# A change to a kernel

A Trainium2 kernel in Tile for eight cores. Each change is traced through the code before it is run; then its result is given, and at the end why.

## The reference

~~~python
import numpy as np
import jax
import jax.numpy as jnp
def _softmax(x, axis=-1):
    return jax.nn.softmax(x, axis=axis)
def _gelu(x):
    return jax.nn.gelu(x, approximate=True)
def _silu(x):
    return jax.nn.silu(x)
def _sigmoid(x):
    return jax.nn.sigmoid(x)
def _layernorm(x, axis=-1, eps=1e-05):
    m = jnp.mean(x, axis=axis, keepdims=True)
    v = jnp.var(x, axis=axis, keepdims=True)
    return (x - m) / jnp.sqrt(v + eps)
def _scatter_add(tgt, idx, src, axis=0):
    return tgt.at[idx].add(src)
def _segment_sum(src, seg, n):
    return jax.ops.segment_sum(src, seg, n)
kernel_name = 'mk_xattn_seq_d1_seqx_r2_879c67'
def setup_float32(seed: int=0):
    np.random.seed(seed)
    _w = jnp.asarray
    def _rec_inputs():
        import jax
        import jax.numpy as jnp
        _rk = jax.random.key(0)
        x = 7.22e-05 + 1 * jax.random.normal(jax.random.fold_in(_rk, 1), (32, 256, 1024), jnp.float32)
        _lenS = 256 - jax.random.randint(jax.random.fold_in(_rk, 7), (32,), 0, max(1, 256 // 4) + 1, jnp.int32)
        _lenS2 = 256 - jax.random.randint(jax.random.fold_in(_rk, 8), (32,), 0, max(1, 256 // 4) + 1, jnp.int32)
        _ctx_2048P = jax.random.normal(jax.random.fold_in(_rk, 11), (32, 16, 1024), jnp.float32)
        _ctx_2048c = jax.random.dirichlet(jax.random.fold_in(_rk, 511), 0.3 * jnp.ones((16,), jnp.float32), (32, 256))
        _ctx_2048t = jnp.einsum('bsk,bkd->bsd', _ctx_2048c, _ctx_2048P)
        _ctx_2048t = _ctx_2048t * jax.lax.rsqrt(jnp.mean(jnp.square(_ctx_2048t)) + 1e-12) * 0.953939
        ctx_2048 = 4.13588e-05 + 0.999923 * (_ctx_2048t + 0.3 * jax.random.normal(jax.random.fold_in(_rk, 611), (32, 256, 1024), jnp.float32))
        return (x, ctx_2048)
    x, ctx_2048 = _rec_inputs()
    def _L0_xattn_setup():
        import jax, jax.numpy as jnp
        import numpy as np
        B, C, N = (8, 256, 1024)
        key = jax.random.key(0)
        ks = jax.random.split(key, 7)
        s = 1.0 / np.sqrt(C)
        return {'x': jax.random.normal(ks[0], (B, C, N), dtype=jnp.float32), 'y': jax.random.normal(ks[1], (B, C, N), dtype=jnp.float32), 'w_qk': jax.random.normal(ks[2], (C, C), dtype=jnp.float32) * s, 'w_v': jax.random.normal(ks[3], (C, C), dtype=jnp.float32) * s, 'b_v': jax.random.normal(ks[4], (C,), dtype=jnp.float32) * s, 'w_t': jax.random.normal(ks[5], (C, C), dtype=jnp.float32) * s, 'b_t': jax.random.normal(ks[6], (C,), dtype=jnp.float32) * s}
    _L0_xattn_all = _L0_xattn_setup()
    _L0_xattn_in = {k: v for k, v in _L0_xattn_all.items() if k in ('w_qk', 'w_v', 'b_v', 'w_t', 'b_t')}
    del _L0_xattn_all
    return {'x': x, 'ctx_2048': ctx_2048, 'L0_xattn_w_qk': _L0_xattn_in['w_qk'], 'L0_xattn_w_v': _L0_xattn_in['w_v'], 'L0_xattn_b_v': _L0_xattn_in['b_v'], 'L0_xattn_w_t': _L0_xattn_in['w_t'], 'L0_xattn_b_t': _L0_xattn_in['b_t']}
def reference_float32(x, ctx_2048, L0_xattn_w_qk, L0_xattn_w_v, L0_xattn_b_v, L0_xattn_w_t, L0_xattn_b_t):
    import jax
    import jax.numpy as jnp
    def _L0_xattn_ref(x, y, w_qk, w_v, b_v, w_t, b_t):
        import jax, jax.numpy as jnp
        import numpy as np
        B, C, N = (8, 256, 1024)
        x_q = jnp.einsum('oc,bcn->bno', w_qk, y)
        x_k = jnp.einsum('oc,bcn->bon', w_qk, x)
        x_v = jnp.einsum('oc,bcn->bon', w_v, x) + b_v[None, :, None]
        energy = jnp.einsum('bnc,bcm->bnm', x_q, x_k)
        attention = jax.nn.softmax(energy, axis=-1)
        attention = attention / (1e-07 + attention.sum(axis=1, keepdims=True))
        x_r = jnp.einsum('bcn,bnm->bcm', x_v, attention)
        x_r = jax.nn.relu(jnp.einsum('oc,bcn->bon', w_t, x - x_r) + b_t[None, :, None])
        return x + x_r
    x = _L0_xattn_ref(x, ctx_2048, L0_xattn_w_qk, L0_xattn_w_v, L0_xattn_b_v, L0_xattn_w_t, L0_xattn_b_t)
    return x
_drawn_inputs = setup_float32
def setup_float32(seed=0):
    import zlib
    import numpy as np
    out = dict(_drawn_inputs(seed))
    spreads = {}
    factors = {}
    for name, (base, spread) in spreads.items():
        noise = np.random.default_rng([zlib.crc32(name.encode()), seed]).standard_normal(out[name].shape)
        drawn = base * np.exp(spread * noise) if base else spread * noise
        out[name] = jnp.asarray(drawn.astype(out[name].dtype))
    for name, factor in factors.items():
        out[name] = (out[name] * factor).astype(out[name].dtype)
    return out
def setup_inputs():
    return {k: jnp.asarray(v).astype(jnp.bfloat16) for k, v in setup_float32(0).items()}
def reference(**inputs):
    out = reference_float32(**{k: v.astype(jnp.float32) for k, v in inputs.items()})
    return jax.tree.map(lambda v: v.astype(jnp.bfloat16), out)
~~~

## The kernel

This version passes the check below.

~~~python
import concourse.bass as bass
from concourse import mybir
from concourse.libnrt import (
    PhysicalAddress,
    get_dma_mask_from_physical,
    logical_to_physical_core_id,
)
from concourse.masks import make_identity
BF = mybir.dt.bfloat16
F32 = mybir.dt.float32
ALU = mybir.AluOpType
ACTF = mybir.ActivationFunctionType
ENG = mybir.EngineType
AX = mybir.AxisListType
NB = 4
DRAM_B = 1
NQ = 4
QW = 256
VP = 264
N_ARMS = 128
N_WARM = 4
def input_shard_spec():
    s = (("core_a", "core_b", "hbm"), None, None)
    return {"x": s, "ctx_2048": s}
def _route(arm, r):
    base = arm.logical - arm.logical % 8
    me = logical_to_physical_core_id(arm.logical, arm.node_id_4, trn_type="TRN2")
    to = logical_to_physical_core_id(base + r, arm.node_id_4, trn_type="TRN2")
    pa = PhysicalAddress.from_phys(to, node_id=arm.node_id_4)
    return pa, get_dma_mask_from_physical(me, to)
def kernel(tc, ins, outs):
    nc = tc.nc
    x, y = ins["x"], ins["ctx_2048"]
    w_qk, w_v, b_v = ins["L0_xattn_w_qk"], ins["L0_xattn_w_v"], ins["L0_xattn_b_v"]
    w_t, b_t = ins["L0_xattn_w_t"], ins["L0_xattn_b_t"]
    out = outs[0]
    with (
        tc.tile_pool(name="const", bufs=1) as cp,
        tc.tile_pool(name="big", bufs=1) as bp,
        tc.tile_pool(name="kxp", bufs=2) as kxp,
        tc.tile_pool(name="ep", bufs=18) as ep,
        tc.tile_pool(name="vp", bufs=2) as vp,
        tc.tile_pool(name="zp", bufs=6) as zp,
        tc.tile_pool(name="st", bufs=8) as st,
        tc.tile_pool(name="pe", bufs=3, space=bass.MemoryType.PSUM) as pe,
        tc.tile_pool(name="pz", bufs=1, space=bass.MemoryType.PSUM) as pz,
        tc.tile_pool(name="pm", bufs=1, space=bass.MemoryType.PSUM) as pm,
        tc.tile_pool(name="dram", bufs=1, space=bass.MemoryType.DRAM) as dp,
    ):
        land = {}
        for b in range(NB):
            for q in range(NQ):
                if b < DRAM_B:
                    land[b, q] = dp.tile([128, 7, 2, QW], BF, name=f"land{b}_{q}")
                else:
                    land[b, q] = bp.tile([128, 7, 2, QW], BF, name=f"land{b}_{q}")
        wqk = cp.tile([128, 2, 256], BF, name="wqk")
        wv = cp.tile([128, 2, 256], BF, name="wv")
        wt = cp.tile([128, 2, 256], BF, name="wt")
        bv = cp.tile([128, 2], BF, name="bv")
        btb = cp.tile([128, 256], BF, name="btb")
        xs = [bp.tile([128, 2, 1024], BF, name=f"xs{b}") for b in range(NB)]
        ys = [bp.tile([128, 2, 1024], BF, name=f"ys{b}") for b in range(NB)]
        xv = [x[b].rearrange("(k p) m -> p k m", p=128) for b in range(NB)]
        yv = [y[b].rearrange("(k p) m -> p k m", p=128) for b in range(NB)]
        nc.sync.dma_start(out=wqk[:], in_=w_qk.rearrange("(k p) c -> p k c", p=128))
        for h in range(2):
            nc.scalar.dma_start(out=xs[0][:, :, h * 512:(h + 1) * 512], in_=xv[0][:, :, h * 512:(h + 1) * 512])
        for h in range(2):
            nc.sync.dma_start(out=ys[0][:, :, h * 512:(h + 1) * 512], in_=yv[0][:, :, h * 512:(h + 1) * 512])
        for t, w in ((wt, w_t), (wv, w_v)):
            nc.sync.dma_start(out=t[:], in_=w.rearrange("(k p) c -> p k c", p=128))
        with nc.allow_non_contiguous_dma(reason="256 bias elements"):
            nc.sync.dma_start(out=bv[:], in_=b_v.rearrange("(k p) -> p k", p=128))
        nc.sync.dma_start(out=btb[:], in_=b_t.rearrange("(o c) -> o c", o=1).to_broadcast([128, 256]))
        for b in range(1, NB):
            nc.sync.dma_start(out=xs[b][:], in_=xv[b])
            nc.sync.dma_start(out=ys[b][:], in_=yv[b])
        ident = cp.tile([128, 128], BF, name="ident")
        make_identity(nc, ident[:])
        warm = cp.tile([128, 512], BF, name="warm")
        tiny = cp.tile([128, 1], F32, name="tiny")
        negI = cp.tile([128, 128], BF, name="negI")
        bvb = cp.tile([128, 2, 128], BF, name="bvb")
        G = cp.tile([128, 2, 256], BF, name="G")
        wtT = cp.tile([128, 2, 256], BF, name="wtT")
        UT = cp.tile([128, 2, 256], BF, name="UT")
        ubn = cp.tile([128, 256], F32, name="ubn")
        cub = cp.tile([128, 256], F32, name="cub")
        kx, E, rs, vs, zt, res = {}, {}, {}, {}, {}, {}
        late = []
        def flush():
            for fn in late:
                fn()
            late.clear()
        def project_k(b, ct, h, p):
            for k in range(2):
                nc.tensor.matmul(p, lhsT=G[:, k, ct * 128:(ct + 1) * 128],
                                 rhs=xs[b][:, k, h * 512:(h + 1) * 512], start=k == 0, stop=k == 1)
        def energy(b, i):
            e = pe.tile([128, 1024], F32, name="e")
            for h in range(2):
                for k in range(2):
                    nc.tensor.matmul(e[:, h * 512:(h + 1) * 512], lhsT=ys[b][:, k, i * 128:(i + 1) * 128],
                                     rhs=kx[b][:, k, h * 512:(h + 1) * 512], start=k == 0, stop=k == 1)
            return e
        def softmax(b, i, e):
            nm = st.tile([128, 1], F32, name="nm")
            nc.vector.tensor_reduce(nm[:], e[:], axis=AX.X, op=ALU.max, negate=True)
            et = ep.tile([128, 1024], BF, name="E")
            s = st.tile([128, 1], F32, name="s")
            nc.scalar.activation(et[:], e[:], ACTF.Exp, bias=nm[:], accum_out=s[:])
            E[b, i] = et
            rs[b, i] = s
        def row_weight(b, i):
            if i == 0:
                vs[b] = vp.tile([128, 8, VP], BF, name="vs")
            r = st.tile([128, 1], F32, name="r")
            nc.vector.reciprocal(r[:], rs[b, i][:])
            nc.vector.tensor_copy(vs[b][:, i, 256:257], r[:])
            rs[b, i] = r
        def project_v(b, i, p):
            for k in range(2):
                nc.tensor.matmul(p, lhsT=xs[b][:, k, i * 128:(i + 1) * 128], rhs=UT[:, k],
                                 start=k == 0, stop=k == 1)
            return lambda: nc.scalar.activation(vs[b][:, i, 0:256], p, ACTF.Copy, scale=rs[b, i][:])
        def attend(b, i):
            if b < NB - 1:
                z = pz.tile([128, 257], F32, name="z")
            else:
                z = pe.tile([128, 1024], F32, name="e")
            for n in range(8):
                nc.tensor.matmul(z[:, 0:257], lhsT=E[b, n][:, i * 128:(i + 1) * 128], rhs=vs[b][:, n, 0:257],
                                 start=n == 0, stop=n == 7)
            c = st.tile([128, 1], F32, name="c")
            nc.vector.tensor_scalar_add(c[:], z[:, 256:257], 1e-7)
            rc = st.tile([128, 1], F32, name="rc")
            nc.vector.reciprocal(rc[:], c[:])
            d = st.tile([128, 256], F32, name="d")
            nc.vector.scalar_tensor_tensor(out=d[:], in0=ubn[:], scalar=rc[:], in1=cub[:],
                                           op0=ALU.mult, op1=ALU.add)
            t = zp.tile([128, 256], BF, name="zt")
            nc.vector.scalar_tensor_tensor(out=t[:], in0=z[:, 0:256], scalar=rc[:], in1=d[:],
                                           op0=ALU.mult, op1=ALU.add)
            zt[b, i] = t
        def final(b, q):
            f = pm.tile([128, 2, QW], F32, name="mm")
            ms = slice(q * QW, (q + 1) * QW)
            for ot in range(2):
                osl = slice(ot * 128, (ot + 1) * 128)
                for k in range(2):
                    nc.tensor.matmul(f[:, ot], lhsT=wtT[:, k, osl], rhs=xs[b][:, k, ms],
                                     start=k == 0, stop=False)
                for j in range(2):
                    nc.tensor.matmul(f[:, ot, j * 128:(j + 1) * 128], lhsT=zt[b, 2 * q + j][:, osl],
                                     rhs=negI[:], start=False, stop=j == 1)
            res[b, q] = bp.tile([128, 2, QW], BF, name=f"res{b}_{q}")
            late.append(lambda: nc.vector.scalar_tensor_tensor(
                out=res[b, q][:], in0=f[:], scalar=0.0, in1=xs[b][:, :, ms], op0=ALU.max, op1=ALU.add))
        with tc.manual_schedule(engines={ENG.PE, ENG.DVE, ENG.Activation}):
            nc.vector.memset(warm[:], 0.0)
            nc.scalar.activation(tiny[:], warm[:, 0:1], ACTF.Exp)
            nc.vector.tensor_scalar_mul(negI[:], ident[:], -1.0)
            wp = pe.tile([128, 1024], F32, name="e")
            for _ in range(N_WARM):
                nc.tensor.matmul(wp[:, 0:512], lhsT=warm[:, 0:128], rhs=warm[:], start=True, stop=True)
            g0 = pm.tile([128, 256], F32, name="mm")
            g1 = pz.tile([128, 256], F32, name="z")
            for ct, g in enumerate((g0, g1)):
                for k in range(2):
                    nc.tensor.matmul(g[:], lhsT=wqk[:, k, ct * 128:(ct + 1) * 128], rhs=wqk[:, k],
                                     start=k == 0, stop=k == 1)
            nc.scalar.copy(G[:, 0], g0[:])
            nc.vector.tensor_copy(G[:, 1], g1[:])
            kx[0] = kxp.tile([128, 2, 1024], BF, name="kx")
            for h in range(2):
                p = pe.tile([128, 2, 512], F32, name="e")
                hs = slice(h * 512, (h + 1) * 512)
                for ct in range(2):
                    project_k(0, ct, h, p[:, ct])
                nc.scalar.copy(kx[0][:, 0, hs], p[:, 0])
                nc.vector.tensor_copy(kx[0][:, 1, hs], p[:, 1])
            for s in range(8 * NB + 11):
                b, i = divmod(s, 8)
                if b < NB:
                    e = energy(b, i)
                if s == 0:
                    tp = pz.tile([128, 2, 2, 128], BF, name="z")
                    for k in range(2):
                        for c in range(2):
                            nc.tensor.transpose(tp[:, c, k], wt[:, k, c * 128:(c + 1) * 128], ident[:])
                if s == 1:
                    u = pm.tile([128, 2, 256], F32, name="mm")
                    for ct in range(2):
                        for k in range(2):
                            nc.tensor.matmul(u[:, ct], lhsT=wv[:, k, ct * 128:(ct + 1) * 128], rhs=wtT[:, k],
                                             start=k == 0, stop=k == 1)
                    nc.scalar.copy(UT[:], u[:])
                    ub = pz.tile([128, 256], F32, name="z")
                    for k in range(2):
                        nc.tensor.matmul(ub[:], lhsT=bvb[:, k], rhs=wtT[:, k], start=k == 0, stop=k == 1)
                lag = 2 if s < 8 else 1
                flush()
                if 1 <= s <= 8 * NB:
                    row_weight(*divmod(s - 1, 8))
                if lag <= s <= 8 * NB:
                    vn = [s - lag] if s != 8 else [s - 2, s - 1]
                    for v, pool in zip(vn, (pm, pz)):
                        p = pool.tile([128, 256], F32, name="mm" if pool is pm else "z")
                        project_v(v // 8, v % 8, p[:])()
                if b < NB:
                    softmax(b, i, e)
                if s == 0:
                    nc.vector.tensor_copy(wtT[:], tp[:].rearrange("p a b c -> p a (b c)"))
                    for k in range(2):
                        nc.vector.tensor_copy(bvb[:, k], bv[:, k:k + 1].to_broadcast([128, 128]))
                if s == 1:
                    nc.vector.tensor_scalar_mul(ubn[:], ub[:], -1e-7)
                    nc.vector.tensor_tensor(out=cub[:], in0=ub[:], in1=btb[:], op=ALU.subtract)
                if s >= 9 and s - 9 < 8 * NB:
                    attend(*divmod(s - 9, 8))
                part = (i - 3 if b == 0 else i / 2) if b + 1 < NB else -1
                if part in (0, 1, 2, 3):
                    ct, h = int(part) % 2, int(part) // 2
                    if part == 0:
                        kx[b + 1] = kxp.tile([128, 2, 1024], BF, name="kx")
                    if b == 0:
                        p = pz.tile([128, 512], F32, name="z")
                        cp_ = nc.vector.tensor_copy
                    else:
                        p = pm.tile([128, 512], F32, name="mm")
                        cp_ = nc.scalar.copy
                    project_k(b + 1, ct, h, p[:])
                    late.append(lambda o=kx[b + 1][:, ct, h * 512:(h + 1) * 512], p=p, cp_=cp_: cp_(o, p[:]))
                q = s - 9 - 1
                if q >= 0 and q % 2 == 1 and q < 8 * NB:
                    final(q // 8, (q % 8) // 2)
            flush()
        chunks = [(b, q) for b in range(NB) for q in range(NQ)]
        allands = [land[c][:] for c in chunks]
        dst = out.rearrange("(r b) (k p) m -> b p r k m", b=NB, p=128)
        with tc.collective(replica_groups=[list(range(8))], shared_outs=allands, sems=len(chunks)) as cc:
            for arm in tc.SwitchCoreId([ENG.Pool, ENG.SP], n=N_ARMS):
                me = arm.logical % 8
                if me:
                    pa, mask = _route(arm, 0)
                    for j, (b, q) in enumerate(chunks):
                        cc.remote_dma(land[b, q][:, me - 1], res[b, q][:],
                                      remote_sem=cc.sems[j], pid=pa.pnc,
                                      routing_id=pa.rid, dma_engine_mask=mask)
                else:
                    cc.wait_entry_barrier(synchronizes=allands)
                    inc = 0
                    for r in range(1, 8):
                        base = arm.logical
                        me_p = logical_to_physical_core_id(base + r, arm.node_id_4, trn_type="TRN2")
                        to_p = logical_to_physical_core_id(base, arm.node_id_4, trn_type="TRN2")
                        inc += bin(get_dma_mask_from_physical(me_p, to_p)).count("1")
                    for j, (b, q) in enumerate(chunks):
                        ms = slice(q * QW, (q + 1) * QW)
                        nc.sync.dma_start(out=dst[b, :, 0, :, ms], in_=res[b, q][:])
                        cc.wait_inc(cc.sems[j], inc, acquire=[land[b, q][:]])
                        for k in range(2):
                            nc.sync.dma_start(out=dst[b, :, 1:8, k, ms], in_=land[b, q][:, :, k])
~~~

## The check

Each version is built for the chip and then run in the instruction-level simulator with its race detector on. The run must end, and the outputs must be finite and agree with the reference within bounds. A version can fail by a data race, a semaphore race, a deadlock, NaN or inf, wrong values, a read of memory that it has not written, or a refusal by the build. The simulator fills memory that was never written with NaN and refuses most reads of bytes that still belong to an earlier tile. Tile gives a tile its slot at its first write; tiles of one tag take their slots in the order in which the code first writes them, while other ready work may be reordered; a deadlock over slots is found when the kernel is built.

## Change 1, to the kernel above

~~~diff
--- before.py
+++ after.py
@@ -85,7 +85,7 @@
         G = cp.tile([128, 2, 256], BF, name="G")
         wtT = cp.tile([128, 2, 256], BF, name="wtT")
         UT = cp.tile([128, 2, 256], BF, name="UT")
-        ubn = cp.tile([128, 256], F32, name="ubn")
+        eps_row = cp.tile([128, 257], F32, name="eps_row")
         cub = cp.tile([128, 256], F32, name="cub")
         kx, E, rs, vs, zt, res = {}, {}, {}, {}, {}, {}
         late = []
@@ -102,7 +102,7 @@
             for h in range(2):
                 for k in range(2):
                     nc.tensor.matmul(e[:, h * 512:(h + 1) * 512], lhsT=ys[b][:, k, i * 128:(i + 1) * 128],
-                                     rhs=kx[b][:, k, h * 512:(h + 1) * 512], start=k == 0, stop=k == 1)
+                                     rhs=kx[b, k, h][:], start=k == 0, stop=k == 1)
             return e
         def softmax(b, i, e):
             nm = st.tile([128, 1], F32, name="nm")
@@ -124,23 +124,23 @@
                 nc.tensor.matmul(p, lhsT=xs[b][:, k, i * 128:(i + 1) * 128], rhs=UT[:, k],
                                  start=k == 0, stop=k == 1)
             return lambda: nc.scalar.activation(vs[b][:, i, 0:256], p, ACTF.Copy, scale=rs[b, i][:])
-        def attend(b, i):
+        def attend_banks(b, first):
             if b < NB - 1:
                 z = pz.tile([128, 257], F32, name="z")
             else:
                 z = pe.tile([128, 1024], F32, name="e")
+            if first:
+                nc.tensor.matmul(z[:, 0:257], lhsT=warm[:, 0:128], rhs=warm[:, 0:257], start=True, stop=True)
+            nc.scalar.copy(z[:, 0:257], eps_row[:])
+            return z
+        def attend(b, i, z):
             for n in range(8):
                 nc.tensor.matmul(z[:, 0:257], lhsT=E[b, n][:, i * 128:(i + 1) * 128], rhs=vs[b][:, n, 0:257],
-                                 start=n == 0, stop=n == 7)
-            c = st.tile([128, 1], F32, name="c")
-            nc.vector.tensor_scalar_add(c[:], z[:, 256:257], 1e-7)
+                                 start=False, stop=n == 7, skip_group_check=True)
             rc = st.tile([128, 1], F32, name="rc")
-            nc.vector.reciprocal(rc[:], c[:])
-            d = st.tile([128, 256], F32, name="d")
-            nc.vector.scalar_tensor_tensor(out=d[:], in0=ubn[:], scalar=rc[:], in1=cub[:],
-                                           op0=ALU.mult, op1=ALU.add)
+            nc.vector.reciprocal(rc[:], z[:, 256:257])
             t = zp.tile([128, 256], BF, name="zt")
-            nc.vector.scalar_tensor_tensor(out=t[:], in0=z[:, 0:256], scalar=rc[:], in1=d[:],
+            nc.vector.scalar_tensor_tensor(out=t[:], in0=z[:, 0:256], scalar=rc[:], in1=cub[:],
                                            op0=ALU.mult, op1=ALU.add)
             zt[b, i] = t
         def final(b, q):
@@ -159,6 +159,7 @@
                 out=res[b, q][:], in0=f[:], scalar=0.0, in1=xs[b][:, :, ms], op0=ALU.max, op1=ALU.add))
         with tc.manual_schedule(engines={ENG.PE, ENG.DVE, ENG.Activation}):
             nc.vector.memset(warm[:], 0.0)
+            nc.vector.memset(eps_row[:, 256:257], 1e-7)
             nc.scalar.activation(tiny[:], warm[:, 0:1], ACTF.Exp)
             nc.vector.tensor_scalar_mul(negI[:], ident[:], -1.0)
             wp = pe.tile([128, 1024], F32, name="e")
@@ -172,14 +173,15 @@
                                      start=k == 0, stop=k == 1)
             nc.scalar.copy(G[:, 0], g0[:])
             nc.vector.tensor_copy(G[:, 1], g1[:])
-            kx[0] = kxp.tile([128, 2, 1024], BF, name="kx")
             for h in range(2):
-                p = pe.tile([128, 2, 512], F32, name="e")
-                hs = slice(h * 512, (h + 1) * 512)
                 for ct in range(2):
-                    project_k(0, ct, h, p[:, ct])
-                nc.scalar.copy(kx[0][:, 0, hs], p[:, 0])
-                nc.vector.tensor_copy(kx[0][:, 1, hs], p[:, 1])
+                    if h == 0:
+                        p = pe.tile([128, 1024], F32, name="e")
+                    else:
+                        p = (pm, pz)[ct].tile([128, 512], F32, name=("mm", "z")[ct])
+                    project_k(0, ct, h, p[:, 0:512])
+                    kx[0, ct, h] = kxp.tile([128, 512], BF, name=f"kx{ct}{h}")
+                    (nc.vector.tensor_copy if ct else nc.scalar.copy)(kx[0, ct, h][:], p[:, 0:512])
             for s in range(8 * NB + 11):
                 b, i = divmod(s, 8)
                 if b < NB:
@@ -201,7 +203,10 @@
                         nc.tensor.matmul(ub[:], lhsT=bvb[:, k], rhs=wtT[:, k], start=k == 0, stop=k == 1)
                 lag = 2 if s < 8 else 1
                 flush()
-                if 1 <= s <= 8 * NB:
+                att = divmod(s - 9, 8) if 9 <= s < 8 * NB + 9 else None
+                if att:
+                    z = attend_banks(att[0], s == 9)
+                if 8 <= s <= 8 * NB:
                     row_weight(*divmod(s - 1, 8))
                 if lag <= s <= 8 * NB:
                     vn = [s - lag] if s != 8 else [s - 2, s - 1]
@@ -210,28 +215,27 @@
                         project_v(v // 8, v % 8, p[:])()
                 if b < NB:
                     softmax(b, i, e)
+                if 1 <= s < 8:
+                    row_weight(0, s - 1)
                 if s == 0:
                     nc.vector.tensor_copy(wtT[:], tp[:].rearrange("p a b c -> p a (b c)"))
                     for k in range(2):
                         nc.vector.tensor_copy(bvb[:, k], bv[:, k:k + 1].to_broadcast([128, 128]))
                 if s == 1:
-                    nc.vector.tensor_scalar_mul(ubn[:], ub[:], -1e-7)
+                    nc.vector.tensor_scalar_mul(eps_row[:, 0:256], ub[:], -1e-7)
                     nc.vector.tensor_tensor(out=cub[:], in0=ub[:], in1=btb[:], op=ALU.subtract)
-                if s >= 9 and s - 9 < 8 * NB:
-                    attend(*divmod(s - 9, 8))
+                if att:
+                    attend(*att, z)
                 part = (i - 3 if b == 0 else i / 2) if b + 1 < NB else -1
                 if part in (0, 1, 2, 3):
                     ct, h = int(part) % 2, int(part) // 2
-                    if part == 0:
-                        kx[b + 1] = kxp.tile([128, 2, 1024], BF, name="kx")
                     if b == 0:
                         p = pz.tile([128, 512], F32, name="z")
-                        cp_ = nc.vector.tensor_copy
                     else:
                         p = pm.tile([128, 512], F32, name="mm")
-                        cp_ = nc.scalar.copy
                     project_k(b + 1, ct, h, p[:])
-                    late.append(lambda o=kx[b + 1][:, ct, h * 512:(h + 1) * 512], p=p, cp_=cp_: cp_(o, p[:]))
+                    kx[b + 1, ct, h] = kxp.tile([128, 512], BF, name=f"kx{ct}{h}")
+                    late.append(lambda o=kx[b + 1, ct, h][:], p=p: nc.vector.tensor_copy(o, p[:]))
                 q = s - 9 - 1
                 if q >= 0 and q % 2 == 1 and q < 8 * NB:
                     final(q // 8, (q % 8) // 2)
~~~

### Trace

Step 1, inventory in diff order.
- `ubn` [128,256] F32 becomes `eps_row` [128,257] F32 in the `const` pool.
- `energy` takes `rhs=kx[b, k, h][:]`, one tile per (k, h).
- `attend` is split. `attend_banks` allocates z (tag "z" in pz, or "e" in pe for b=3), issues one matmul if `first`, then a ScalarE copy of `eps_row` into z. The eight matmuls take `start=False`. Tags "c" and "d" go, and the last op reads `cub`.
- A memset of column 256 of `eps_row` is added.
- The kx prologue uses two "e" tiles, one "mm" and one "z", and kxp tags kx00, kx10, kx01, kx11.
- In the loop, `att` and `attend_banks` come after `flush`. `row_weight` runs early only for s≥8, and after softmax for s=1..7.
- The s==1 op writes `eps_row[:, 0:256]`. Later kx copies all go to VectorE through `late`.

Step 2, names and initial bytes. Are all 257 columns of `eps_row` written before use? Column 256 gets `memset(eps_row[:, 256:257], 1e-7)`; columns 0..255 get `tensor_scalar_mul(eps_row[:, 0:256], ub[:], -1e-7)` at s=1. The first reader is at s=9. No mention of `ubn` remains. The dummy matmul reads `warm[:, 0:128]` and `warm[:, 0:257]`, inside the 512 zeroed columns.

Step 3, kx indices. The old read was `kx[b][:, k, h*512...]`, where the middle index was the projection's ct. The new key is `kx[0, ct, h]` or `kx[b + 1, ct, h]`, read as `kx[b, k, h]`. Prologue keys are (0,0,0), (0,1,0), (0,0,1), (0,1,1), all before `energy(0, 0)`. For b=0, part = i-3 creates kx[1] at s=3,4,5,6, written in the flushes at s=4..7; `energy(1,0)` is at s=8. For b=1, parts are at s=8,10,12,14 and copies at 9,11,13,15; `energy(2,0)` is at s=16. For b=2 the last copy is at s=23, before s=24. Names and halves agree.

Step 4, kx slots. Each tag has two slots of 1 KiB, so 4·2·1 = 8 KiB, the former size. kx[2,0,0] is first written at s=9 and takes kx[0,0,0]'s slot, last read at s=7. kx[3,0,0] is written at s=17, after kx[1]'s last read at s=15. No cycle arises.

Step 5, prologue PSUM. `wp` takes the first "e" slot and the h=0 tiles take the other two. For h=1, pm and pz were held by g0 and g1, whose copies to G come earlier. The copies of h=1 free pm (ScalarE) and pz (VectorE). `tp` takes pz at s=0 after that copy; `u` takes pm at s=1. The e tile of `energy(0,0)` reuses wp's slot, whose writers all precede it. pe 3×2 banks + 1 + 1 is still 8.

Step 6, do the written bits let the seed survive? The Trainium skill's PSUM page says ScalarE and VectorE writes change no has_written bits, and that a matmul without `first_mm` adds where the bit is set and overwrites where clear. A nonzero seed is therefore unsafe unless every one of columns 0..256 has its bit set in all four quadrants.
At s=8, `zip(vn, (pm, pz))` gives v=7 a [128,256] tile in pz; its `start=True` clears the whole bank and sets columns 0..255 only. Column 256 would be clear, losing 1e-7. At s=9 `first` is true, and the dummy `start=True` matmul covers `z[:, 0:257]` with M=128, so all needed bits are set. The ScalarE copy follows, then eight adds.

Step 7, does anything clear pz's bits between s=10 and s=32? From s=9 `vn` has one element, so only pm is used. Parts for b≥1 take pm; the b=0 parts ended at s=6. `final` uses pm. `tp` and `ub` are from s=0 and 1. Hence only attend tiles use the pz bank, none with start=True after s=9; middle trip s=20, attend(1,3), finds bits 0..256 still set.

Step 8, b=3. attend(3,0) is at s=33, and z comes from pe with no dummy. The three pe slots were last used by energies 29, 30, 31. Each wrote both 512-column halves with `start=k == 0` then k=1, setting every column's bit over 128 partitions. z starts in the slot's first bank, 257 of 512 columns. The eight z tiles of s=33..40 reuse these slots with no later clear. The bits hold to the last trip. `wp` covered only 512 columns, but energies overwrote that slot's state long before.

Step 9, values. The old result was z·rc + (−1e-7·ub)·rc + cub, with rc = 1/(z256+1e-7). The new one is (z − 1e-7·ub)·rc + cub with the same denominator. The algebra is equal; the seed is fp32 and accumulates in fp32.

Step 10, operand legality. ScalarE writes fp32 from SBUF to PSUM, which the PSUM page permits. `reciprocal` reads a PSUM column. The scalar_tensor_tensor has one PSUM tensor, `z`, and one SBUF tensor, `cub`. The matmul has 257 columns, inside a bank. `skip_group_check=True` is behaviour not printed; it is consistent with deliberate opening on a seed.

Step 11, row_weight moved. Does project_v find its r? At s=2, v=0 uses row_weight(0,0), done at the end of s=1, which also creates vs[0]. At s=7, v=5 was done at s=6. At s=8 the early branch does (0,7), and (0,6) was done at s=7; then v=6 and 7. At s=9, row_weight(1,0) creates vs[1] before v=8. The last is s=32, (3,7). Each runs exactly once. The "s" tile lives one softmax longer, against 8 slots.

Step 12, slot order under the manual schedule. At s=10 the ScalarE seed waits for z of s=9, whose VectorE readers come earlier in program order. At s=9 z waits for the ScalarE copy of v=7 from s=8. In pm, a part's tile (even s) is read in the next flush, before that step's project_v; `final` (odd s) leaves f until the next flush likewise. vs[2] starts at s=17, after attend(0,7) at s=16. E index 18 (s=18) needs E[0,0], freed at s=16. Every wait points backward.

Step 13, bank conflicts. Dummy matmul, ScalarE seed, eight matmuls and VectorE reads touch the same z tile, so tracked overlaps order each pair. The e tiles and pm lie in other banks. The collective is untouched, and res keys and timing of `final` remain.

Step 14, weighing. No fault was found. The riskiest access is the non-zero ScalarE seed under `start=False`. It is closed for pz by `if first:` with its 257-column start=True matmul, and for pe by the full-width energy matmuls. Residual doubt rests on how builder and simulator treat bits across tiles of one slot; the forecast is a pass.

Verdict before the run: it passes the check (chance of passing: 87 in 100).

### Result

The version passed the check.

## Why change 1 passed

A near version gave wrong values:

~~~text
AssertionError: relative error 5.629687e+01 > 2e-2
assert 56.2968678663367 < 0.02
~~~

From that version to this one:

~~~diff
--- before.py
+++ after.py
@@ -125,9 +125,11 @@
                                  start=k == 0, stop=k == 1)
             return lambda: nc.scalar.activation(vs[b][:, i, 0:256], p, ACTF.Copy, scale=rs[b, i][:])
-        def attend_banks(b):
+        def attend_banks(b, first):
             if b < NB - 1:
                 z = pz.tile([128, 257], F32, name="z")
             else:
                 z = pe.tile([128, 1024], F32, name="e")
+            if first:
+                nc.tensor.matmul(z[:, 0:257], lhsT=warm[:, 0:128], rhs=warm[:, 0:257], start=True, stop=True)
             nc.scalar.copy(z[:, 0:257], eps_row[:])
             return z
@@ -204,5 +206,5 @@
                 att = divmod(s - 9, 8) if 9 <= s < 8 * NB + 9 else None
                 if att:
-                    z = attend_banks(att[0])
+                    z = attend_banks(att[0], s == 9)
                 if 8 <= s <= 8 * NB:
                     row_weight(*divmod(s - 1, 8))
~~~

The change seeds z with `nc.scalar.copy(z[:, 0:257], eps_row[:])` and opens the group with `start=False`. The deciding rule is from the PSUM page: a ScalarE write leaves the written-bits alone, and such a matmul adds where a bit is set and overwrites where it is clear.

At s=8, v=7 is projected into the pz bank. Its `start=k == 0` matmul clears the bits of the whole bank and then sets columns 0 to 255 only. Column 256 enters s=9 clear. In the near version `attend_banks(att[0])` has no matmul of its own, so in attend(0, 0) the n=0 matmul overwrites the 1e-7 in column 256, while the seed `-1e-7 * ub` in columns 0 to 255 survives. From s=10 on, column 256 is set. The loss is thus confined to attend(0, 0). Where a column sum of the attention is tiny, `rc` becomes huge and magnifies the unmatched seed; that is the likely source of relative error 5.629687e+01. The message names no tile.

The passing version issues the 257-column `start=True` matmul on `warm` under `if first:`, before the seed. No later pz writer starts a group. For b=3, the energies of s=29, 30 and 31 set every column of the three pe slots.

The trace in hindsight. The forecast was right. Step 6 decided it: it found column 256 clear after v=7 and named the loss of 1e-7 that the near version shows. Steps 7 and 8 carried the bits through s=32 and s=33..40. The result settles the doubt in step 14 about bits across tiles of one slot: the simulator keeps them with the bank. It also shows that the builder accepts `skip_group_check=True`, which step 10 left to unprinted behaviour. Slot reuse in steps 4, 5 and 12 built without a deadlock. A run on a chip is not run; the PSUM page states the same bit rule for trn2.

To carry over. When a matmul group opens with `start=False` on a nonzero ScalarE or VectorE seed, find the last `start=True` matmul or bf16 transpose in that physical bank and check that matmuls since its clear have set every column the seed covers, in every quadrant it covers, the odd last column included.
